# A change to a kernel

A Trainium2 kernel in raw Bass. Each change is traced through the code before it is run; then its result is given, and at the end why.

## The inputs

From the reference program:

~~~python
kernel_name = 'mk_adaln_d1_jaxref_r8_2eb056'
~~~

The reference program's inputs, by name, type and shape:

~~~text
L0_attn_x: float32 [2, 1024, 128]
L0_attn_W_dq: float32 [128, 32]
L0_attn_W_uq: float32 [32, 128]
L0_attn_W_dkv: float32 [128, 32]
L0_attn_W_uk: float32 [32, 128]
L0_attn_W_uv: float32 [32, 128]
L0_attn_W_o: float32 [128, 128]
L0_ffn_Wr1: float32 [128, 32]
L0_ffn_br1: float32 [32]
L0_ffn_Wr2: float32 [32, 8]
L0_ffn_br2: float32 [8]
L0_ffn_Ws1: float32 [128, 512]
L0_ffn_bs1: float32 [512]
L0_ffn_Ws2: float32 [512, 128]
L0_ffn_bs2: float32 [128]
L0_ffn_We1: float32 [8, 128, 512]
L0_ffn_be1: float32 [8, 512]
L0_ffn_We2: float32 [8, 512, 128]
L0_ffn_be2: float32 [8, 128]
L0_c: float32 [2, 128]
L0_wmod: float32 [128, 768]
~~~

## The kernel

This version passes the check below. Parts that the changes do not touch are left out, as marked.

~~~python
from contextlib import ExitStack
import concourse.bass as bass
from concourse import mybir
ALU = mybir.AluOpType
ACT = mybir.ActivationFunctionType
AX_X = mybir.AxisListType.X
F32 = mybir.dt.float32
BF16 = mybir.dt.bfloat16
U32 = mybir.dt.uint32
P = 128
LOWEST = -3.0e38
EPS = 1e-5
SLOTS = [0, 7, 1, 6, 2, 5, 3, 4]
HQ = 4
DK = 8
VW = 32
NEG_ROW = 96
CROSS = 72
def score_units():
    out = []
    for j in SLOTS:
        w = 1024 - P * j
        n = 1 if w > 512 else (2 if w > 256 else 4)
        pitch = 1024 // n if w > 256 or n == 1 else w
        out.append([(j, h, n, w, pitch) for h in range(0, HQ, n)])
    return out
def max_units():
    out = []
    for i in range(8):
        w = P * (i + 1)
        if w > 512:
            out += [(i, 0, 512, False, 0), (i, 512, w - 512, True, 1)]
        else:
            out.append((i, 0, w, True, 0))
    return out
def adaln_layer(nc, x, cT, wmod, wdqT, wdkvT, wuq, wuk, wuv, wo, wr1, br1, wr2, br2,
                ws1, ws2, bs2, we1, we2, be2, b1T, out):
    B, S, C = x.shape
    assert (B, S, C) == (2, 1024, 128)
    NT = B * S // P
    NE = we1.shape[0]
    FF = ws1.shape[1]
    NF = FF // P
    NQ = 16 // HQ
    T = B * NQ
    UNITS = score_units()
    NU = sum(len(u) for u in UNITS)
    UBASE = [sum(len(u) for u in UNITS[:s]) for s in range(9)]
    MAXU = [(h, *m) for h in range(HQ) for m in max_units()]
    NM = len(MAXU)
    AUX0 = NM + 1
    AUXN = NM + 3
    NLOAD = 12
    STEPS = 4
    with ExitStack() as ctx:
        def sb(name, shape, dt):
            return ctx.enter_context(nc.sbuf_tensor(name, shape, dt))
        def sem(name):
            return ctx.enter_context(nc.semaphore(name))
        sc = ctx.enter_context(nc.psum_tensor("sc", [P, 4, 512], F32))
        aux = ctx.enter_context(nc.psum_tensor("aux", [P, 2, 512], F32))
        oacc = ctx.enter_context(nc.psum_tensor("oacc", [P, 2, 512], F32))
# ... lines 63 to 75 left out
        ident = sb("ident", [P, P], F32)
        identb = sb("identb", [P, P], BF16)
        after = sb("after", [P, P], BF16)
        slab = sb("slab", [P, 512], F32)
# ... lines 80 to 84 left out
        gabs = sb("gabs", [P, 2, B, C], F32)
        gsgn = sb("gsgn", [P, 2, B, C], F32)
# ... lines 87 to 95 left out
        r1 = sb("r1", [P, 2, 512], F32)
        valt = sb("valt", [P, NT, C], F32)
        S1 = sb("S1", [P, 2, 2, HQ * S], BF16)
        S2 = sb("S2", [P, 2, 2, HQ * S], BF16)
        vb = sb("vb", [P, 2, 8, HQ, VW], F32)
        pr = sb("pr", [P, 2, HQ, S], F32)
        mxp = sb("mxp", [P, 2, HQ * 8, 2], F32)
        negm = sb("negm", [P, HQ * 8], F32)
        negr = sb("negr", [P, HQ * 8], F32)
        neg3 = sb("neg3", [P, 3, HQ * 8], BF16)
        negT = sb("negT", [96, P], BF16)
        osb = sb("osb", [P, 2, 512], F32)
        rden = sb("rden", [P, 2, 4, HQ], F32)
# ... lines 109 to 133 left out
        kd = nc.dram_tensor("k_parts", [T, HQ, 3, DK, S], BF16, kind="Internal").ap()
        qd = nc.dram_tensor("q_parts", [T, HQ, 3, DK, S], BF16, kind="Internal").ap()
        names = """x_in0 x_in1 w_in w2_in parts_out0 parts_out1 s1_in0 s1_in1 s2_in0 s2_in1 negrow y_out ew0 ew1
# ... lines 137 to 139 left out
            vb_ready pv_done o_done at_ready at_done pj_ready x2_done var2_ready std2_ready
# ... lines 141 to 146 left out
        s1_in = [s["s1_in0"], s["s1_in1"]]
        s2_in = [s["s2_in0"], s["s2_in1"]]
        ew = [s["ew0"], s["ew1"]]
        block = ctx.enter_context(nc.Block())
        QK = [(b, kq, half) for b in range(B) for kq in range(2) for half in range(2)]
        qk_bank = [sc[:, 2, :], sc[:, 3, :], oacc[:, 1, :]]
        @block.sync
        def _(sp):
# ... lines 155 to 162 left out
            def store_parts(b):
                for kq, dst in ((0, kd), (1, qd)):
                    for part in range(3):
                        done = 4 * b + 2 * kq + 2
                        sp.wait_ge((s["hi_ready"], s["mid_ready"], s["lo_ready"])[part], done)
                        sp.dma_start(
                            dst[NQ * b:NQ * b + NQ, :, part, :, :].rearrange("t h d n -> (t h) d n"),
                            parts[:, kq, part, b * S:(b + 1) * S]).then_inc(parts_out[b], 16)
            def load_s1(u, p):
                sp.wait_ge(parts_out[p], 96)
                sp.sem_inc(s["passed_s"], 1)
                kt = kd[bass.ds(NQ * p + u, 1)].rearrange("t h a d n -> (t h) a d n")
                qt = qd[bass.ds(NQ * p + u, 1)].rearrange("t h a d n -> (t h) a d n")
                for a in range(3):
                    sp.dma_start(S1[24 * a:24 * a + 24, p, 0, :].rearrange("r (h n) -> r h n", h=HQ),
                                 kt.rearrange("h b d n -> (b d) h n")).then_inc(s1_in[p], 16)
                    for b in range(3):
                        r = 24 * a + 8 * b
                        sp.dma_start(S1[r:r + 8, p, 1, :].rearrange("r (h n) -> r h n", h=HQ),
                                     qt[:, a, :, :].rearrange("h d n -> d h n")).then_inc(s1_in[p], 16)
            def copy_s2(p):
                for kq in range(2):
                    sp.dma_start(S2[0:CROSS, p, kq, :], S1[0:CROSS, p, kq, :]).then_inc(s2_in[p], 16)
            def neg_rows(p):
                sp.dma_start(S2[NEG_ROW:NEG_ROW + 3, p, 1, :].rearrange("r (s q) -> r s q", q=P),
                             negT[:, :]).then_inc(s["negrow"], 16)
            store_parts(0)
            load_s1(0, 0)
            sp.wait_ge(s1_in[0], 16 * NLOAD)
            sp.wait_ge(s["pad_ready"], 1)
            copy_s2(0)
            store_parts(1)
            load_s1(0, 1)
            sp.wait_ge(s["aux_free"], AUX0)
            neg_rows(0)
            def body(t, u, p, load, more):
                if load:
                    sp.wait_ge(s["aux_ready"], AUX0 + AUXN * t - 1)
                    sp.wait_ge(s2_in[p], 32 * u + 32)
                    load_s1(u + 1, p)
                if more:
                    sp.wait_ge(s1_in[1 - p], 16 * NLOAD * (u + p + 1))
                    sp.sem_inc(s["passed_s"], 1)
                    sp.wait_ge(s["score_ready"], NU * t + UBASE[1])
                    copy_s2(1 - p)
                    sp.wait_ge(s["aux_free"], AUX0 + AUXN * t + NM + 1)
                    neg_rows(1 - p)
            with sp.Fori(0, T // 2 - 1) as u:
                for p in range(2):
                    body(2 * u + p, u, p, True, True)
            body(T - 2, T // 2 - 1, 0, False, True)
            sp.wait_ge(s["score_ready"], NU * T)
            with sp.Fori(0, NE // 2) as u:
                for p in range(2):
                    e = 2 * u + p
                    sp.wait_ge(s["dn_ready"], STEPS * e + 1)
                    sp.sem_inc(s["passed_s"], 1)
# ... lines 220 to 231 left out
            def chained(ins):
                link[0] += 1
                ins.then_inc(s["chain_p"], 1)
                pool.wait_ge(s["chain_p"], link[0])
# ... lines 236 to 263 left out
            def split_max(v):
                pool.sem_inc(s["passed_p"], 1)
                pool.tensor_copy(neg3[:, 0, :], negm[:, :]).then_inc(s["chain_p"], 1)
                pool.wait_ge(s["chain_p"], v + 1)
                pool.tensor_tensor(negr[:, :], negm[:, :], neg3[:, 0, :], ALU.subtract).then_inc(s["chain_p"], 1)
                pool.wait_ge(s["chain_p"], v + 2)
                pool.sem_inc(s["passed_p"], 1)
                pool.tensor_copy(neg3[:, 1, :], negr[:, :]).then_inc(s["chain_p"], 1)
                pool.wait_ge(s["chain_p"], v + 3)
                pool.tensor_tensor(neg3[:, 2, :], negr[:, :], neg3[:, 1, :], ALU.subtract).then_inc(s["neg3_ready"], 1)
            def values(u, p):
                pool.wait_ge(s["v_done"], 4)
                src = valt[:, 8 * p:8 * p + 8, bass.ds(HQ * DK * u, HQ * DK)]
                pool.tensor_copy(vb[:, p, :, :, 0:DK],
                                 src.rearrange("p j (h d) -> p j h d", h=HQ)).then_inc(s["vb_ready"], 1)
# ... lines 279 to 282 left out
            def body(t, u, p):
                pool.wait_ge(s["pv_done"], 8 * t + 1)
                values(u + p, 1 - p)
                pool.wait_ge(s["negm_ready"], t + 2)
                split_max(base + 3 * t + 3)
# ... lines 288 to 301 left out
        def _(act):
            act.sem_inc(s["o_done"], 1)
# ... lines 304 to 308 left out
            def root(b):
                act.wait_ge(s["var_ready"], b + 1)
                act.activation(std[:, 8 * b:8 * b + 8], var[:, 8 * b:8 * b + 8], ACT.Sqrt).then_inc(s["std_ready"], 1)
            def h_out(g):
                act.wait_ge(s["xT_ready"], g + 1)
                if g == 0:
                    act.wait_ge(s["mod_done"], 1)
                act.activation(hT[:, 512 * g:512 * g + 512], sc[:, g % 2, :], ACT.Identity,
                               bias=modT[:, 0, g // 2:g // 2 + 1],
                               scale=scl[:, 0, g // 2:g // 2 + 1]).then_inc(s["hT_ready"], 1)
            def hi(n):
                b, kq, half = QK[n]
                act.wait_ge(s["qk_ready"], n + 1)
                act.activation(parts[:, kq, 0, b * S + 512 * half:b * S + 512 * half + 512], qk_bank[n % 3],
                               ACT.Copy).then_inc(s["hi_ready"], 1)
            def mid(n):
                b, kq, half = QK[n]
                act.wait_ge(s["r1_ready"], n + 1)
                act.activation(parts[:, kq, 1, b * S + 512 * half:b * S + 512 * half + 512], r1[:, n % 2, :],
                               ACT.Copy).then_inc(s["mid_ready"], 1)
            def v_out(g):
                act.wait_ge(s["v_ready"], g + 1)
                act.activation(
                    valt[:, 4 * g:4 * g + 4, :], aux[:, g % 2, :].rearrange("p (n c) -> p n c", n=4),
                    ACT.Copy).then_inc(s["v_done"], 1)
# ... lines 334 to 344 left out
            def exps(t, slot):
                for n, (j, h, nh, w, pitch) in enumerate(UNITS[slot]):
                    g = NU * t + UBASE[slot] + n
                    act.wait_ge(s["score_ready"], g + 1)
                    if n == 0:
                        if not isinstance(t, int) or 8 * t + slot > 1:
                            act.wait_ge(s["pv_done"], 8 * t + slot)
                    buf = (UBASE[slot] + n) % 2
                    src = sc[:, 2 * buf:2 * buf + 2, :].rearrange("p a c -> p (a c)")
                    src = src[:, 0:nh * pitch].rearrange("p (h c) -> p h c", h=nh)[:, :, 0:w]
                    act.activation(pr[:, slot % 2, h:h + nh, P * j:P * j + w], src, ACT.Exp,
                                   scale=float(DK) ** -0.5).then_inc(s["exp_done"], 1)
            def o_out(t, c, aux_before):
                act.wait_ge(s["pv_done"], 8 * t + 8 + c)
                if c == 0:
                    act.wait_ge(s["aux_ready"], aux_before)
                act.activation(osb[:, c, :], oacc[:, c, :], ACT.Copy).then_inc(s["o_done"], 1)
            exps(0, 0)
            def body(t, more):
                for slot in range(1, 8):
                    exps(t, slot)
                o_out(t, 0, AUX0 + AUXN * t)
                o_out(t, 1, None)
                if more:
                    exps(t + 1, 0)
            with act.Fori(0, T // 2 - 1) as u:
                for p in range(2):
                    body(2 * u + p, True)
            body(T - 2, True)
            body(T - 1, False)
            for g in range(4):
                act.wait_ge(s["at_ready"], g + 1)
                if g >= 2:
                    act.wait_ge(s["pj_ready"], g - 1)
                act.activation(aT[:, g % 2, :], sc[:, g, :], ACT.Copy).then_inc(s["at_done"], 1)
            act.wait_ge(s["var2_ready"], 1)
            act.activation(std[:, :], var[:, :], ACT.Sqrt).then_inc(s["std2_ready"], 1)
            for g in range(4):
                act.wait_ge(s["x2T_ready"], g + 1)
                act.activation(h2T[:, 512 * g:512 * g + 512], sc[:, g, :], ACT.Identity,
                               bias=modT[:, 3, g // 2:g // 2 + 1],
                               scale=scl[:, 1, g // 2:g // 2 + 1]).then_inc(s["h2T_ready"], 1)
                act.wait_ge(s["rt_ready"], g + 1)
                act.activation(r1T[0:32, 512 * g:512 * g + 512], aux[0:32, g % 2, :], ACT.Relu,
# ... lines 389 to 393 left out
            def silu(k, c, bias):
                for f in range(NF):
                    act.wait_ge(s["up_ready"], NF * k + f + 1)
                    if f == 0 and (not isinstance(k, int) or k >= 2):
                        act.wait_ge(s["dn_ready"], k - 1)
                    act.activation(sT[:, c % 2, f, 0:512], sc[:, f, :], ACT.Silu,
                                   bias=bias[:, f:f + 1]).then_inc(s["silu_done"], 1)
# ... lines 401 to 410 left out
        def _(dve):
            link = [0]
            def chained(ins):
                link[0] += 1
                ins.then_inc(s["chain_v"], 1)
                dve.wait_ge(s["chain_v"], link[0])
            def tile_stats(n):
                dve.bn_stats(stats[:, n, :], x_sb[:, n, :])
            def rstd(ns, wait):
                dve.wait_ge(*wait)
                chained(dve.reciprocal(rst[:, ns], std[:, ns]))
                chained(dve.tensor_tensor(nwt[:, ns], rst[:, ns], rst[:, ns], ALU.mult))
                chained(dve.tensor_tensor(nwt[:, ns], nwt[:, ns], var[:, ns], ALU.mult))
                chained(dve.tensor_scalar(nwt[:, ns], nwt[:, ns], -0.5, 1.5, ALU.mult, ALU.add))
                chained(dve.tensor_tensor(rst[:, ns], rst[:, ns], nwt[:, ns], ALU.mult))
            def aggregate(ns, done):
                ins = None
                for n in ns:
                    ins = dve.bn_stats(stats[:, n, :], x_sb[:, n, :])
                chained(ins)
                for n in ns:
                    ins = dve.bn_aggr(mv[:, n, :], stats[:, n, :])
                chained(ins)
                dve.tensor_scalar(var[:, ns[0]:ns[-1] + 1], mv[:, ns[0]:ns[-1] + 1, 1], EPS, None,
                                  ALU.add).then_inc(done, 1)
            def normalise(n, done):
                dve.tensor_scalar(xn[:, n, :], x_sb[:, n, :], mv[:, n, 0:1], rst[:, n:n + 1], ALU.subtract,
                                  ALU.mult).then_inc(done, 1)
# ... lines 439 to 463 left out
            def residue(n):
                b, kq, half = QK[n]
                dve.wait_ge(s["hi_ready"], n + 1)
                if n >= 2:
                    dve.wait_ge(s["lo_ready"], n - 1)
                dve.tensor_tensor(r1[:, n % 2, :], qk_bank[n % 3],
                                  parts[:, kq, 0, b * S + 512 * half:b * S + 512 * half + 512],
                                  ALU.subtract).then_inc(s["r1_ready"], 1)
# ... lines 472 to 480 left out
            def partial_maxima(a0, p):
                for k, (h, i, k0, w, diagonal, place) in enumerate(MAXU):
                    bank = aux[:, (a0[1] + k) % 2, 0:w]
                    at = mxp[:, p, 8 * h + i, place:place + 1]
                    dve.wait_ge(s["aux_ready"], a0[0] + k + 1)
                    if diagonal:
                        dve.sem_inc(s["passed_v"], 1)
                        ins = dve.tensor_tensor_reduce(bank, bank, slab[:, 512 - w:512], 1.0, LOWEST,
                                                       ALU.add, ALU.max, at)
                    else:
                        ins = dve.tensor_reduce(at, bank, AX_X, ALU.max)
                    ins.then_inc(s["aux_free"], 1)
                dve.wait_ge(s["aux_free"], a0[0] + NM)
            def maxima(p):
                dve.tensor_reduce(negm[:, :], mxp[:, p, :, :], AX_X, ALU.max, negate=True).then_inc(s["negm_ready"], 1)
            def neg_out(a, par):
                dve.wait_ge(s["aux_ready"], a + 1)
                dve.tensor_copy(negT[:, :], aux[0:96, par, 0:64].bitcast(BF16)).then_inc(s["aux_free"], 1)
            def attn_out(u, p, c, a, par, v):
                dve.wait_ge(s["aux_ready"], a + 1)
                ps = aux[:, par, :].rearrange("p (i h c) -> p i h c", i=4, h=HQ)
                dve.reciprocal(rden[:, c, :, :], ps[:, :, :, DK]).then_inc(s["chain_v"], 1)
                dve.wait_ge(s["chain_v"], v + 1)
                dst = attn[:, 8 * p + 4 * c:8 * p + 4 * c + 4, bass.ds(HQ * DK * u, HQ * DK)]
                dve.tensor_tensor(dst.rearrange("p i (h c) -> p i h c", h=HQ), ps[:, :, :, 0:DK],
                                  rden[:, c, :, :].unsqueeze(3).broadcast_to([P, 4, HQ, DK]),
                                  ALU.mult).then_inc(s["aux_free"], 1)
            dve.wait_ge(s["const_ready"], 5)
            partial_maxima((0, 0), 0)
            maxima(0)
            neg_out(NM, NM % 2)
            base = link[0]
            def body(t, u, p, more):
                a0 = AUX0 + AUXN * t
                par = (AUX0 + AUXN * p) % 2
                if more:
                    partial_maxima((a0, par), 1 - p)
                    dve.wait_ge(s["neg3_ready"], t + 1)
                    maxima(1 - p)
                    dve.wait_ge(s["negrow"], 16 * t + 16)
                    neg_out(a0 + NM, (par + NM) % 2)
                n = NM + 1 if more else 0
                for c in range(2):
                    attn_out(u, p, c, a0 + n + c, (par + n + c) % 2, base + 2 * t + c)
            with dve.Fori(0, T // 2 - 1) as u:
                for p in range(2):
                    body(2 * u + p, u, p, True)
            body(T - 2, T // 2 - 1, 0, True)
            body(T - 1, T // 2 - 1, 1, False)
            link[0] = base + 2 * T
            for g in range(4):
                dve.wait_ge(s["pj_ready"], g + 1)
                ins = dve.tensor_tensor(x_sb[:, 4 * g:4 * g + 4, :], oacc[:, g % 2, :].rearrange("p (n c) -> p n c", n=4),
                                        x_sb[:, 4 * g:4 * g + 4, :], ALU.add)
                ins.then_inc(s["x2_done"], 1)
            dve.wait_ge(s["x2_done"], 4)
            aggregate(list(range(NT)), s["var2_ready"])
            rstd(slice(0, NT), (s["std2_ready"], 1))
# ... lines 539 to 571 left out
            def down_bank(c):
                return oacc[:, c % 2, :].rearrange("p (n c) -> p n c", n=4)
# ... lines 574 to 603 left out
        def _(pe):
            pe.sem_inc(s["pv_done"], 1)
            pe.wait_ge(s["w_in"], 128)
# ... lines 607 to 620 left out
            def x_turn(g):
                if g >= 2:
                    pe.wait_ge(s["hT_ready"], g - 1)
                for i in range(4):
                    n = 4 * g + i
                    pe.wait_ge(s["xn_ready"], n + 1)
                    ins = pe.transpose(sc[:, g % 2, P * i:P * i + P], xn[:, n, :], ident[:, :])
                ins.then_inc(s["xT_ready"], 1)
            def project(n):
                b, kq, half = QK[n]
                pe.wait_ge(s["hT_ready"], 2 * b + half + 1)
                if n >= 3:
                    pe.wait_ge(s["r1_ready"], n - 2)
                pe.matmul(qk_bank[n % 3], wqkv[:, 1 - kq, :], hT[:, b * S + 512 * half:b * S + 512 * half + 512],
                          start=True, stop=True).then_inc(s["qk_ready"], 1)
            def project_v(g):
                if g >= 2:
                    pe.wait_ge(s["v_done"], g - 1)
                elif g == 1:
                    pe.wait_ge(s["mod_done"], 1)
                for i in range(4):
                    n = 4 * g + i
                    ins = pe.matmul(aux[:, g % 2, P * i:P * i + P], hT[:, P * n:P * n + P], wqkv[:, 2, :],
                                    start=True, stop=True)
                ins.then_inc(s["v_ready"], 1)
# ... lines 646 to 658 left out
            def max_scores(a0, par, p, units):
                for k in units:
                    h, i, k0, w, diagonal, place = MAXU[k]
                    a = a0 + k
                    if not isinstance(a, int) or a >= 2:
                        pe.wait_ge(s["aux_free"], a - 1)
                    ins = pe.matmul(aux[:, (par + k) % 2, 0:w], S1[0:CROSS, p, 1, S * h + P * i:S * h + P * i + P],
                                    S1[0:CROSS, p, 0, S * h + k0:S * h + k0 + w], start=True, stop=True)
                    ins.then_inc(s["aux_ready"], 1)
            def turn_max(a, par, n):
                pe.wait_ge(s["neg3_ready"], n)
                pe.wait_ge(s["aux_free"], a - 1)
                pe.transpose(aux[0:96, par, 0:64].bitcast(BF16), neg3[:, :, :].rearrange("p a c -> p (a c)"),
                             identb[:, :]).then_inc(s["aux_ready"], 1)
            def scores(t, slot, p):
                for n, (j, h0, nh, w, pitch) in enumerate(UNITS[slot]):
                    g = NU * t + UBASE[slot] + n
                    if not isinstance(g, int) or g >= 2:
                        pe.wait_ge(s["exp_done"], g - 1)
                    if slot == 0 and n == 0:
                        pe.wait_ge(s["negrow"], 16 * t + 16)
                    buf = (UBASE[slot] + n) % 2
                    dst = sc[:, 2 * buf:2 * buf + 2, :].rearrange("p a c -> p (a c)")
                    for k in range(nh):
                        h = h0 + k
                        for c in range(0, w, 512):
                            m = min(512, w - c)
                            q = S * h + P * j + c
                            pe.matmul(dst[:, pitch * k + c:pitch * k + c + m],
                                            S2[0:NEG_ROW + 3, p, 0, S * h + P * j:S * h + P * j + P],
                                            S2[0:NEG_ROW + 3, p, 1, q:q + m], start=True, stop=True)
                        ins = pe.matmul(dst[:, pitch * k:pitch * k + P], identb[:, :], after[:, :],
                                        start=False, stop=True, skip_group_check=True)
                    ins.then_inc(s["score_ready"], 1)
            def weigh(t, slot, p):
                j = SLOTS[slot]
                pe.wait_ge(s["exp_done"], NU * t + UBASE[slot + 1])
                if slot == 0:
                    pe.wait_ge(s["vb_ready"], t + 1)
                    pe.wait_ge(s["o_done"], 2 * t + 1)
                for c in range(2):
                    q0 = max(512 * c, P * j)
                    if q0 >= 512 * c + 512:
                        continue
                    for h in range(HQ):
                        ins = pe.matmul(oacc[VW * h:VW * h + VW, c, q0 - 512 * c:512], vb[:, p, j, h, :],
                                        pr[:, slot % 2, h, q0:512 * c + 512],
                                        start=(slot == 0), stop=(slot == (6 if c == 0 else 7)))
                ins.then_inc(s["pv_done"], 1)
            def turn_out(t, c, a, par):
                pe.wait_ge(s["o_done"], 2 * t + c + 2)
                pe.wait_ge(s["aux_free"], a - 1)
                for i in range(4):
                    ins = pe.transpose(aux[:, par, P * i:P * i + P], osb[:, c, P * i:P * i + P], ident[:, :])
                ins.then_inc(s["aux_ready"], 1)
            def body(t, u, p, more):
                a0 = AUX0 + AUXN * t
                par = (AUX0 + AUXN * p) % 2
                per = NM // 6
                for slot in range(1, 8):
                    scores(t, slot, p)
                    if slot == 7:
                        pass
                    if more and slot == 1:
                        pe.wait_ge(s1_in[1 - p], 16 * NLOAD * (u + p + 1))
                    if more and slot < 7:
                        max_scores(a0, par, 1 - p, range(per * (slot - 1), per * slot))
                    weigh(t, slot - 1, p)
                if more:
                    turn_max(a0 + NM, (par + NM) % 2, t + 2)
                weigh(t, 7, p)
                n = NM + 1 if more else 0
                for c in range(2):
                    turn_out(t, c, a0 + n + c, (par + n + c) % 2)
            def next_scores(t, u, p):
                pe.wait_ge(s2_in[1 - p], 32 * (u + p + 1))
                scores(t + 1, 0, 1 - p)
            pe.wait_ge(s["v_done"], 4)
            pe.wait_ge(s1_in[0], 16 * NLOAD)
            max_scores(0, 0, 0, range(NM))
            turn_max(NM, NM % 2, 1)
            pe.wait_ge(s2_in[0], 32)
            pe.wait_ge(s["r1_ready"], 8)
            scores(0, 0, 0)
            with pe.Fori(0, T // 2 - 1) as u:
                for p in range(2):
                    body(2 * u + p, u, p, True)
                    next_scores(2 * u + p, u, p)
            body(T - 2, T // 2 - 1, 0, True)
            next_scores(T - 2, T // 2 - 1, 0)
            body(T - 1, T // 2 - 1, 1, False)
            pe.wait_ge(s["exp_done"], NU * T)
            pe.wait_ge(s["aux_free"], AUX0 + AUXN * (T - 1) + 2)
            pe.wait_ge(s["wog_ready"], 1)
            for g in range(5):
                if g < 4:
                    for i in range(4):
                        n = 4 * g + i
                        ins = pe.transpose(sc[:, g, P * i:P * i + P], attn[:, n, :],
                                           ident[:, :])
                    ins.then_inc(s["at_ready"], 1)
                if g:
                    k = g - 1
                    pe.wait_ge(s["at_done"], k + 1)
                    if k >= 2:
                        pe.wait_ge(s["x2_done"], k - 1)
# ... lines 765 to 790 left out
            def up(k, c, w):
                for f in range(NF):
                    if not isinstance(k, int) or k >= 1:
                        pe.wait_ge(s["silu_done"], NF * k + f - NF + 1)
                    pe.matmul(sc[:, f, :], w[:, P * f:P * f + P], h2T[:, 512 * c:512 * c + 512],
                              start=True, stop=True).then_inc(s["up_ready"], 1)
# ... lines 797 to 822 left out
            def first_up(k, p):
                up(k, 0, wup[:, p, :])
# ... lines 825 to 828 left out
            def rest(k0, p):
                for c in range(1, STEPS):
                    up(k0 + c, c, wup[:, p, :])
                    down(k0 + c - 1, c - 1, wdn[:, p, :, :], False)
            def finish(k0, p, count):
                pe.wait_ge(ew[1 - p], count)
                first_up(k0 + STEPS, 1 - p)
                down(k0 + 3, 3, wdn[:, p, :, :], False)
# ... lines 837 to 846 left out
def kernel(**inputs):
# ... lines 848 to 853 left out
    NE, F = a["ffn_be1"].shape
# ... lines 855 to 864 left out
    for name, v in data.items():
        v = _np.ascontiguousarray(v)
        arrays[f"in_{name}"] = v
        args.append(nc.dram_tensor(f"in_{name}", v.shape, _mybir.dt.from_np(v.dtype), kind="ExternalInput").ap())
    out = nc.dram_tensor("out_y", a["attn_x"].shape, _mybir.dt.float32, kind="ExternalOutput").ap()
# ... lines 870 to 873 left out
~~~

## The check

Each version is built for the chip and then run in the instruction-level simulator with its race detector on. The run must end, and the outputs must be finite and agree with the reference within bounds. A version can fail by a data race, a semaphore race, a deadlock, NaN or inf, wrong values, a read of memory that it has not written, or a refusal by the build. The simulator fills memory that was never written with NaN and refuses most reads of bytes that still belong to an earlier tile. The race detector takes semaphore waits and drains, with what follows from them, as order. Queue order serves between TensorE's matmuls and transposes, except in the row-tile case below; on another engine it does not order a compute instruction's write after an earlier compute instruction's read, whatever the distance. It also counts as data races, when nothing orders them, two engines on one PSUM bank and 32-partition quadrant, reads included; two matmuls from different row tiles of one tiling mode into one bank and quadrant; and two Pool instructions in which different Q7 cores both read or both write the same 16 partitions, the cores being counted from each operand's start partition. A wait on an engine's compute instruction covers its earlier compute instructions. Most reads of SBUF or PSUM bytes last written under another tensor's name are refused, padding included.

## Change 1, to the kernel above

~~~diff
--- before.py
+++ after.py
@@ -33,6 +33,27 @@
         else:
             out.append((i, 0, w, True, 0))
     return out
+def pair_steps(q):
+    units = score_units()
+    return [(slot, n) for slot in (2 * q, 2 * q + 1) for n in range(len(units[slot]))]
+TURN = (1, 2, 3, 0)
+def aux_plan(nm, more, ahead):
+    plan = {}
+    for q in TURN:
+        steps = len(pair_steps(q))
+        units = []
+        if q in (1, 2) and more:
+            units = [("max", 1, nm // 2 + (q - 1) * nm // 4 + k) for k in range(nm // 4)]
+        if q in (3, 0) and ahead:
+            units = [("max", 2, (0 if q == 3 else nm // 4) + k) for k in range(nm // 4)]
+        n = len(units)
+        plan[q] = [units[n * i // steps:n * (i + 1) // steps] for i in range(steps)]
+    if more:
+        plan[3][TURN_STEP].append(("turn", 0, 0))
+        plan[0][3].append(("out", 0, 0))
+        plan[0][4].append(("out", 1, 0))
+    return plan
+TURN_STEP = 3
 def adaln_layer(nc, x, cT, wmod, wdqT, wdkvT, wuq, wuk, wuv, wo, wr1, br1, wr2, br2,
                 ws1, ws2, bs2, we1, we2, be2, b1T, out):
     B, S, C = x.shape
@@ -48,8 +69,12 @@
     UBASE = [sum(len(u) for u in UNITS[:s]) for s in range(9)]
     MAXU = [(h, *m) for h in range(HQ) for m in max_units()]
     NM = len(MAXU)
-    AUX0 = NM + 1
+    AUX0 = NM + NM // 2 + 1
     AUXN = NM + 3
+    FULL = aux_plan(NM, True, True)
+    NOT_AHEAD = aux_plan(NM, True, False)
+    TURNED = NM // 2 + sum(len(x) for x in FULL[3][:TURN_STEP]) + len(FULL[3][TURN_STEP]) - 1
+    FIRST = 4
     NLOAD = 12
     STEPS = 4
     with ExitStack() as ctx:
@@ -82,8 +107,6 @@
         modT = sb("modT", [P, 6, B], F32)
         scl = sb("scl", [P, 2, B], F32)
         gB = sb("gB", [P, 2, B, C], F32)
-        gabs = sb("gabs", [P, 2, B, C], F32)
-        gsgn = sb("gsgn", [P, 2, B, C], F32)
         wog = sb("wog", [P, B, C], F32)
         stats = sb("stats", [P, NT, 6], F32)
         mv = sb("mv", [P, NT, 2], F32)
@@ -93,18 +116,20 @@
         nwt = sb("nwt", [P, NT], F32)
         hT = sb("hT", [P, NT * P], F32)
         parts = sb("parts", [P, 2, 3, NT * P], BF16)
-        r1 = sb("r1", [P, 2, 512], F32)
         valt = sb("valt", [P, NT, C], F32)
         S1 = sb("S1", [P, 2, 2, HQ * S], BF16)
         S2 = sb("S2", [P, 2, 2, HQ * S], BF16)
         vb = sb("vb", [P, 2, 8, HQ, VW], F32)
         pr = sb("pr", [P, 2, HQ, S], F32)
+        prs = sb("prs", [P, HQ, 512], F32)
         mxp = sb("mxp", [P, 2, HQ * 8, 2], F32)
         negm = sb("negm", [P, HQ * 8], F32)
         negr = sb("negr", [P, HQ * 8], F32)
+        gsgn, gabs = (pr[:, 0, k, 0:2 * B * C].rearrange("p (k b c) -> p k b c", k=2, b=B) for k in range(2))
         neg3 = sb("neg3", [P, 3, HQ * 8], BF16)
         negT = sb("negT", [96, P], BF16)
         osb = sb("osb", [P, 2, 512], F32)
+        r1 = osb
         rden = sb("rden", [P, 2, 4, HQ], F32)
         attn = sb("attn", [P, NT, C], F32)
         xn = attn
@@ -137,7 +162,7 @@
             const_ready pad_ready chain_v chain_p chain_a cs_ready csb_ready comp_ready wqkv_ready mod_ready mod_done
             var_ready std_ready xn_ready xT_ready hT_ready qk_ready hi_ready r1_ready mid_ready lo_ready
             v_ready v_done aux_ready aux_free negm_ready neg3_ready score_ready exp_done
-            vb_ready pv_done o_done at_ready at_done pj_ready x2_done var2_ready std2_ready
+            vb_ready pv_done o_done out_turned at_ready at_done pj_ready x2_done var2_ready std2_ready
             xn2_ready x2T_ready h2T_ready rt_ready r1T_ready lg_ready ge_ready gx_ready gp_ready wgt_ready wt_ready
             wT_ready up_ready silu_done dn_ready acc_done cur_ready y_ready wog_ready
             passed_v passed_s passed_p""".split()
@@ -193,24 +218,26 @@
             copy_s2(0)
             store_parts(1)
             load_s1(0, 1)
-            sp.wait_ge(s["aux_free"], AUX0)
+            sp.wait_ge(s["aux_free"], NM + FIRST + 1)
             neg_rows(0)
-            def body(t, u, p, load, more):
+            sp.wait_ge(s2_in[0], 32)
+            load_s1(1, 0)
+            def body(t, u, p, load, whole=True):
+                sp.wait_ge(s1_in[1 - p], 16 * NLOAD * (u + p + 1))
+                sp.sem_inc(s["passed_s"], 1)
+                sp.wait_ge(s["score_ready"], NU * t + UBASE[2])
+                copy_s2(1 - p)
+                sp.wait_ge(s["aux_free"], AUX0 + AUXN * t + (TURNED if whole else NM // 2) + 1)
+                neg_rows(1 - p)
                 if load:
-                    sp.wait_ge(s["aux_ready"], AUX0 + AUXN * t - 1)
-                    sp.wait_ge(s2_in[p], 32 * u + 32)
-                    load_s1(u + 1, p)
-                if more:
-                    sp.wait_ge(s1_in[1 - p], 16 * NLOAD * (u + p + 1))
-                    sp.sem_inc(s["passed_s"], 1)
-                    sp.wait_ge(s["score_ready"], NU * t + UBASE[1])
-                    copy_s2(1 - p)
-                    sp.wait_ge(s["aux_free"], AUX0 + AUXN * t + NM + 1)
-                    neg_rows(1 - p)
-            with sp.Fori(0, T // 2 - 1) as u:
+                    sp.wait_ge(s2_in[1 - p], 32 * (u + p + 1))
+                    load_s1(u + 1 + p, 1 - p)
+            with sp.Fori(0, T // 2 - 2) as u:
                 for p in range(2):
-                    body(2 * u + p, u, p, True, True)
-            body(T - 2, T // 2 - 1, 0, False, True)
+                    body(2 * u + p, u, p, True)
+            body(T - 4, T // 2 - 2, 0, True)
+            body(T - 3, T // 2 - 2, 1, False)
+            body(T - 2, T // 2 - 1, 0, False, whole=False)
             sp.wait_ge(s["score_ready"], NU * T)
             with sp.Fori(0, NE // 2) as u:
                 for p in range(2):
@@ -342,36 +369,45 @@
                 mid(4 * b + 3)
                 v_out(2 * b)
                 v_out(2 * b + 1)
-            def exps(t, slot):
-                for n, (j, h, nh, w, pitch) in enumerate(UNITS[slot]):
+            def exps(t, q, steps):
+                for slot, n in steps:
+                    j, h, nh, w, pitch = UNITS[slot][n]
                     g = NU * t + UBASE[slot] + n
+                    if n == 0:
+                        used = 8 * t + (2 * q + 1 if slot % 2 else 2 * q - 2)
+                        if not isinstance(t, int) or used > 1:
+                            act.wait_ge(s["pv_done"], used)
                     act.wait_ge(s["score_ready"], g + 1)
-                    if n == 0:
-                        if not isinstance(t, int) or 8 * t + slot > 1:
-                            act.wait_ge(s["pv_done"], 8 * t + slot)
                     buf = (UBASE[slot] + n) % 2
                     src = sc[:, 2 * buf:2 * buf + 2, :].rearrange("p a c -> p (a c)")
                     src = src[:, 0:nh * pitch].rearrange("p (h c) -> p h c", h=nh)[:, :, 0:w]
-                    act.activation(pr[:, slot % 2, h:h + nh, P * j:P * j + w], src, ACT.Exp,
-                                   scale=float(DK) ** -0.5).then_inc(s["exp_done"], 1)
-            def o_out(t, c, aux_before):
+                    if slot % 2:
+                        dst = prs[:, h:h + nh, P * j - 512:P * j - 512 + w]
+                    else:
+                        dst = pr[:, q % 2, h:h + nh, P * j:P * j + w]
+                    act.activation(dst, src, ACT.Exp, scale=float(DK) ** -0.5).then_inc(s["exp_done"], 1)
+            def o_out(t, c):
                 act.wait_ge(s["pv_done"], 8 * t + 8 + c)
-                if c == 0:
-                    act.wait_ge(s["aux_ready"], aux_before)
+                if not isinstance(t, int) or t >= 1:
+                    act.wait_ge(s["out_turned"], 2 * t - 1 + c)
                 act.activation(osb[:, c, :], oacc[:, c, :], ACT.Copy).then_inc(s["o_done"], 1)
-            exps(0, 0)
-            def body(t, more):
-                for slot in range(1, 8):
-                    exps(t, slot)
-                o_out(t, 0, AUX0 + AUXN * t)
-                o_out(t, 1, None)
-                if more:
-                    exps(t + 1, 0)
+            exps(0, 0, pair_steps(0))
+            def body(t, last=False):
+                for q in (1, 2, 3):
+                    exps(t, q, pair_steps(q))
+                if not last:
+                    exps(t + 1, 0, pair_steps(0)[0:2])
+                o_out(t, 0)
+                if not last:
+                    exps(t + 1, 0, pair_steps(0)[2:3])
+                o_out(t, 1)
+                if not last:
+                    exps(t + 1, 0, pair_steps(0)[3:])
             with act.Fori(0, T // 2 - 1) as u:
                 for p in range(2):
-                    body(2 * u + p, True)
-            body(T - 2, True)
-            body(T - 1, False)
+                    body(2 * u + p)
+            body(T - 2)
+            body(T - 1, last=True)
             for g in range(4):
                 act.wait_ge(s["at_ready"], g + 1)
                 if g >= 2:
@@ -478,27 +514,28 @@
                 normalise(n, s["xn_ready"])
             for n in range(4, 8):
                 residue(n)
-            def partial_maxima(a0, p):
-                for k, (h, i, k0, w, diagonal, place) in enumerate(MAXU):
-                    bank = aux[:, (a0[1] + k) % 2, 0:w]
-                    at = mxp[:, p, 8 * h + i, place:place + 1]
-                    dve.wait_ge(s["aux_ready"], a0[0] + k + 1)
-                    if diagonal:
-                        dve.sem_inc(s["passed_v"], 1)
-                        ins = dve.tensor_tensor_reduce(bank, bank, slab[:, 512 - w:512], 1.0, LOWEST,
-                                                       ALU.add, ALU.max, at)
-                    else:
-                        ins = dve.tensor_reduce(at, bank, AX_X, ALU.max)
-                    ins.then_inc(s["aux_free"], 1)
-                dve.wait_ge(s["aux_free"], a0[0] + NM)
-            def maxima(p):
+            def bank(a):
+                return aux[:, a % 2, :]
+            def max_unit(k, a, par, p):
+                h, i, k0, w, diagonal, place = MAXU[k]
+                src = bank(par)[:, 0:w]
+                at = mxp[:, p, 8 * h + i, place:place + 1]
+                dve.wait_ge(s["aux_ready"], a + 1)
+                if diagonal:
+                    dve.sem_inc(s["passed_v"], 1)
+                    ins = dve.tensor_tensor_reduce(src, src, slab[:, 512 - w:512], 1.0, LOWEST, ALU.add, ALU.max, at)
+                else:
+                    ins = dve.tensor_reduce(at, src, AX_X, ALU.max)
+                ins.then_inc(s["aux_free"], 1)
+            def maxima(p, a):
+                dve.wait_ge(s["aux_free"], a)
                 dve.tensor_reduce(negm[:, :], mxp[:, p, :, :], AX_X, ALU.max, negate=True).then_inc(s["negm_ready"], 1)
             def neg_out(a, par):
                 dve.wait_ge(s["aux_ready"], a + 1)
-                dve.tensor_copy(negT[:, :], aux[0:96, par, 0:64].bitcast(BF16)).then_inc(s["aux_free"], 1)
+                dve.tensor_copy(negT[:, :], bank(par)[0:96, 0:64].bitcast(BF16)).then_inc(s["aux_free"], 1)
             def attn_out(u, p, c, a, par, v):
                 dve.wait_ge(s["aux_ready"], a + 1)
-                ps = aux[:, par, :].rearrange("p (i h c) -> p i h c", i=4, h=HQ)
+                ps = bank(par).rearrange("p (i h c) -> p i h c", i=4, h=HQ)
                 dve.reciprocal(rden[:, c, :, :], ps[:, :, :, DK]).then_inc(s["chain_v"], 1)
                 dve.wait_ge(s["chain_v"], v + 1)
                 dst = attn[:, 8 * p + 4 * c:8 * p + 4 * c + 4, bass.ds(HQ * DK * u, HQ * DK)]
@@ -506,27 +543,39 @@
                                   rden[:, c, :, :].unsqueeze(3).broadcast_to([P, 4, HQ, DK]),
                                   ALU.mult).then_inc(s["aux_free"], 1)
             dve.wait_ge(s["const_ready"], 5)
-            partial_maxima((0, 0), 0)
-            maxima(0)
-            neg_out(NM, NM % 2)
+            for k in range(NM):
+                max_unit(k, k, k, 0)
+            maxima(0, NM)
+            for k in range(FIRST):
+                max_unit(k, NM + k, NM + k, 1)
+            neg_out(NM + FIRST, NM + FIRST)
+            for k in range(FIRST, NM // 2):
+                max_unit(k, NM + 1 + k, NM + 1 + k, 1)
             base = link[0]
-            def body(t, u, p, more):
+            def body(t, u, p, plan):
+                a = 0
                 a0 = AUX0 + AUXN * t
-                par = (AUX0 + AUXN * p) % 2
-                if more:
-                    partial_maxima((a0, par), 1 - p)
-                    dve.wait_ge(s["neg3_ready"], t + 1)
-                    maxima(1 - p)
-                    dve.wait_ge(s["negrow"], 16 * t + 16)
-                    neg_out(a0 + NM, (par + NM) % 2)
-                n = NM + 1 if more else 0
-                for c in range(2):
-                    attn_out(u, p, c, a0 + n + c, (par + n + c) % 2, base + 2 * t + c)
+                par = AUX0 + AUXN * p
+                for q in TURN:
+                    for kind, k, unit in [x for step in plan[q] for x in step]:
+                        if kind == "max":
+                            max_unit(unit, a0 + a, par + a, (p + k) % 2)
+                        elif kind == "turn":
+                            dve.wait_ge(s["negrow"], 16 * t + 16)
+                            neg_out(a0 + a, par + a)
+                        else:
+                            attn_out(u, p, k, a0 + a, par + a, base + 2 * t + k)
+                        a += 1
+                    if q == 2:
+                        dve.wait_ge(s["neg3_ready"], t + 1)
+                        maxima(1 - p, a0 + a)
+                return a
             with dve.Fori(0, T // 2 - 1) as u:
                 for p in range(2):
-                    body(2 * u + p, u, p, True)
-            body(T - 2, T // 2 - 1, 0, True)
-            body(T - 1, T // 2 - 1, 1, False)
+                    body(2 * u + p, u, p, FULL)
+            a = AUX0 + AUXN * (T - 2) + body(T - 2, T // 2 - 1, 0, NOT_AHEAD)
+            for c in range(2):
+                attn_out(T // 2 - 1, 1, c, a + c, a + c, base + 2 * (T - 1) + c)
             link[0] = base + 2 * T
             for g in range(4):
                 dve.wait_ge(s["pj_ready"], g + 1)
@@ -656,99 +705,116 @@
                 project(n)
             project_v(2)
             project_v(3)
-            def max_scores(a0, par, p, units):
-                for k in units:
-                    h, i, k0, w, diagonal, place = MAXU[k]
-                    a = a0 + k
-                    if not isinstance(a, int) or a >= 2:
-                        pe.wait_ge(s["aux_free"], a - 1)
-                    ins = pe.matmul(aux[:, (par + k) % 2, 0:w], S1[0:CROSS, p, 1, S * h + P * i:S * h + P * i + P],
-                                    S1[0:CROSS, p, 0, S * h + k0:S * h + k0 + w], start=True, stop=True)
-                    ins.then_inc(s["aux_ready"], 1)
+            def max_scores(k, a, par, p):
+                h, i, k0, w, diagonal, place = MAXU[k]
+                if not isinstance(a, int) or a >= 2:
+                    pe.wait_ge(s["aux_free"], a - 1)
+                pe.matmul(aux[:, par % 2, 0:w], S1[0:CROSS, p, 1, S * h + P * i:S * h + P * i + P],
+                          S1[0:CROSS, p, 0, S * h + k0:S * h + k0 + w], start=True, stop=True).then_inc(s["aux_ready"], 1)
             def turn_max(a, par, n):
                 pe.wait_ge(s["neg3_ready"], n)
                 pe.wait_ge(s["aux_free"], a - 1)
-                pe.transpose(aux[0:96, par, 0:64].bitcast(BF16), neg3[:, :, :].rearrange("p a c -> p (a c)"),
+                pe.transpose(aux[0:96, par % 2, 0:64].bitcast(BF16), neg3[:, :, :].rearrange("p a c -> p (a c)"),
                              identb[:, :]).then_inc(s["aux_ready"], 1)
-            def scores(t, slot, p):
-                for n, (j, h0, nh, w, pitch) in enumerate(UNITS[slot]):
-                    g = NU * t + UBASE[slot] + n
-                    if not isinstance(g, int) or g >= 2:
-                        pe.wait_ge(s["exp_done"], g - 1)
-                    if slot == 0 and n == 0:
-                        pe.wait_ge(s["negrow"], 16 * t + 16)
-                    buf = (UBASE[slot] + n) % 2
-                    dst = sc[:, 2 * buf:2 * buf + 2, :].rearrange("p a c -> p (a c)")
-                    for k in range(nh):
-                        h = h0 + k
-                        for c in range(0, w, 512):
-                            m = min(512, w - c)
-                            q = S * h + P * j + c
-                            pe.matmul(dst[:, pitch * k + c:pitch * k + c + m],
-                                            S2[0:NEG_ROW + 3, p, 0, S * h + P * j:S * h + P * j + P],
-                                            S2[0:NEG_ROW + 3, p, 1, q:q + m], start=True, stop=True)
-                        ins = pe.matmul(dst[:, pitch * k:pitch * k + P], identb[:, :], after[:, :],
-                                        start=False, stop=True, skip_group_check=True)
-                    ins.then_inc(s["score_ready"], 1)
-            def weigh(t, slot, p):
+            def score_unit(t, slot, n, p):
+                j, h0, nh, w, pitch = UNITS[slot][n]
+                g = NU * t + UBASE[slot] + n
+                if not isinstance(g, int) or g >= 2:
+                    pe.wait_ge(s["exp_done"], g - 1)
+                if slot == 0 and n == 0:
+                    pe.wait_ge(s["negrow"], 16 * t + 16)
+                buf = (UBASE[slot] + n) % 2
+                dst = sc[:, 2 * buf:2 * buf + 2, :].rearrange("p a c -> p (a c)")
+                for k in range(nh):
+                    h = h0 + k
+                    for c in range(0, w, 512):
+                        m = min(512, w - c)
+                        q = S * h + P * j + c
+                        pe.matmul(dst[:, pitch * k + c:pitch * k + c + m],
+                                  S2[0:NEG_ROW + 3, p, 0, S * h + P * j:S * h + P * j + P],
+                                  S2[0:NEG_ROW + 3, p, 1, q:q + m], start=True, stop=True)
+                    ins = pe.matmul(dst[:, pitch * k:pitch * k + P], identb[:, :], after[:, :],
+                                    start=False, stop=True, skip_group_check=True)
+                ins.then_inc(s["score_ready"], 1)
+            def weigh(t, slot, c, p):
                 j = SLOTS[slot]
-                pe.wait_ge(s["exp_done"], NU * t + UBASE[slot + 1])
-                if slot == 0:
+                q0 = max(512 * c, P * j)
+                if c == 0 or slot % 2:
+                    pe.wait_ge(s["exp_done"], NU * t + UBASE[slot + 1])
+                if slot == 0 and c == 0:
                     pe.wait_ge(s["vb_ready"], t + 1)
                     pe.wait_ge(s["o_done"], 2 * t + 1)
-                for c in range(2):
-                    q0 = max(512 * c, P * j)
-                    if q0 >= 512 * c + 512:
-                        continue
-                    for h in range(HQ):
-                        ins = pe.matmul(oacc[VW * h:VW * h + VW, c, q0 - 512 * c:512], vb[:, p, j, h, :],
-                                        pr[:, slot % 2, h, q0:512 * c + 512],
-                                        start=(slot == 0), stop=(slot == (6 if c == 0 else 7)))
-                ins.then_inc(s["pv_done"], 1)
+                for h in range(HQ):
+                    if slot % 2:
+                        src = prs[:, h, q0 - 512:512]
+                    else:
+                        src = pr[:, slot // 2 % 2, h, q0:512 * c + 512]
+                    ins = pe.matmul(oacc[VW * h:VW * h + VW, c, q0 - 512 * c:512], vb[:, p, j, h, :], src,
+                                    start=(slot == 0), stop=(slot == (6 if c == 0 else 7)))
+                if c == 1:
+                    ins.then_inc(s["pv_done"], 1)
             def turn_out(t, c, a, par):
                 pe.wait_ge(s["o_done"], 2 * t + c + 2)
                 pe.wait_ge(s["aux_free"], a - 1)
                 for i in range(4):
-                    ins = pe.transpose(aux[:, par, P * i:P * i + P], osb[:, c, P * i:P * i + P], ident[:, :])
+                    ins = pe.transpose(aux[:, par % 2, P * i:P * i + P], osb[:, c, P * i:P * i + P], ident[:, :])
                 ins.then_inc(s["aux_ready"], 1)
-            def body(t, u, p, more):
+                pe.sem_inc(s["out_turned"], 1)
+            def weigh_pair(t, q, p, step):
+                if step < 2:
+                    weigh(t, 2 * q, step, p)
+                if step == 1:
+                    weigh(t, 2 * q + 1, 1, p)
+            def body(t, u, p, plan, more):
+                a = 0
                 a0 = AUX0 + AUXN * t
-                par = (AUX0 + AUXN * p) % 2
-                per = NM // 6
-                for slot in range(1, 8):
-                    scores(t, slot, p)
-                    if slot == 7:
-                        pass
-                    if more and slot == 1:
-                        pe.wait_ge(s1_in[1 - p], 16 * NLOAD * (u + p + 1))
-                    if more and slot < 7:
-                        max_scores(a0, par, 1 - p, range(per * (slot - 1), per * slot))
-                    weigh(t, slot - 1, p)
-                if more:
-                    turn_max(a0 + NM, (par + NM) % 2, t + 2)
-                weigh(t, 7, p)
-                n = NM + 1 if more else 0
-                for c in range(2):
-                    turn_out(t, c, a0 + n + c, (par + n + c) % 2)
-            def next_scores(t, u, p):
-                pe.wait_ge(s2_in[1 - p], 32 * (u + p + 1))
-                scores(t + 1, 0, 1 - p)
+                par = AUX0 + AUXN * p
+                for q in TURN if more else (1, 2, 3):
+                    at = (t + 1, 1 - p) if q == 0 else (t, p)
+                    if q == 0:
+                        pe.wait_ge(s2_in[1 - p], 32 * (u + p + 1))
+                    if q == 3 and plan is FULL:
+                        pe.wait_ge(s1_in[p], 16 * NLOAD * (u + 2))
+                    for step, (slot, n) in enumerate(pair_steps(q)):
+                        score_unit(at[0], slot, n, at[1])
+                        weigh_pair(t, (q - 1) % 4, p, step)
+                        for kind, k, unit in plan[q][step] if plan else ():
+                            if kind == "max":
+                                max_scores(unit, a0 + a, par + a, (p + k) % 2)
+                            elif kind == "turn":
+                                turn_max(a0 + a, par + a, t + 2)
+                            else:
+                                turn_out(t, k, a0 + a, par + a)
+                            a += 1
+                return a
             pe.wait_ge(s["v_done"], 4)
             pe.wait_ge(s1_in[0], 16 * NLOAD)
-            max_scores(0, 0, 0, range(NM))
-            turn_max(NM, NM % 2, 1)
+            for k in range(NM):
+                max_scores(k, k, k, 0)
+            pe.wait_ge(s1_in[1], 16 * NLOAD)
+            for k in range(FIRST):
+                max_scores(k, NM + k, NM + k, 1)
+            turn_max(NM + FIRST, NM + FIRST, 1)
+            for k in range(FIRST, NM // 4):
+                max_scores(k, NM + 1 + k, NM + 1 + k, 1)
             pe.wait_ge(s2_in[0], 32)
             pe.wait_ge(s["r1_ready"], 8)
-            scores(0, 0, 0)
+            per = NM // 4 // len(pair_steps(0))
+            for step, (slot, n) in enumerate(pair_steps(0)):
+                score_unit(0, slot, n, 0)
+                for k in range(NM // 4 + per * step, NM // 4 + per * step + per):
+                    max_scores(k, NM + 1 + k, NM + 1 + k, 1)
             with pe.Fori(0, T // 2 - 1) as u:
                 for p in range(2):
-                    body(2 * u + p, u, p, True)
-                    next_scores(2 * u + p, u, p)
-            body(T - 2, T // 2 - 1, 0, True)
-            next_scores(T - 2, T // 2 - 1, 0)
-            body(T - 1, T // 2 - 1, 1, False)
+                    body(2 * u + p, u, p, FULL, True)
+            a = AUX0 + AUXN * (T - 2) + body(T - 2, T // 2 - 1, 0, NOT_AHEAD, True)
+            body(T - 1, T // 2 - 1, 1, None, False)
+            for step in range(2):
+                weigh_pair(T - 1, 3, 1, step)
+            for c in range(2):
+                turn_out(T - 1, c, a + c, a + c)
             pe.wait_ge(s["exp_done"], NU * T)
-            pe.wait_ge(s["aux_free"], AUX0 + AUXN * (T - 1) + 2)
+            pe.wait_ge(s["aux_free"], a + 2)
             pe.wait_ge(s["wog_ready"], 1)
             for g in range(5):
                 if g < 4:
~~~

### Trace

1. The hunks, in the diff's order.
 - `pair_steps`, `TURN`, `aux_plan`, `TURN_STEP`: a static plan that spreads aux-bank work over score steps.
 - Constants: `AUX0 = NM + NM // 2 + 1`, `FULL`, `NOT_AHEAD`, `TURNED`, `FIRST = 4`.
 - Buffers: own `gabs`, `gsgn` and `r1` removed, `prs` added; `gsgn, gabs` become views of `pr`, and `r1 = osb`.
 - Semaphore `out_turned` added.
 - sync: S1 loads moved ahead by one task; new thresholds on `aux_free` and `score_ready`.
 - act: `exps` by pairs, odd slots into `prs`; `o_out` waits on `out_turned`.
 - vector: `partial_maxima` split into `max_unit`; new prologue and plan-driven body.
 - tensor: `max_scores` per unit, `score_unit`, `weigh` per half, `weigh_pair`, new prologue, body and tail.

2. Constants. `max_units()` gives one unit for each of i=0..3 and two for each of i=4..7, so 12; times HQ=4, `NM` = 48. Units per slot: j=0: 4, j=7: 1, j=1: 4, j=6: 1, j=2: 4, j=5: 2, j=3: 4, j=4: 2. `UBASE` = 0,4,5,9,10,14,16,20,22 and `NU` = 22. `pair_steps` has 5, 5, 6, 6 steps for q=0..3. `AUX0` = 48+24+1 = 73 and `AUXN` = 51. T = 8.

3. Does the full plan hold 51 items? q1: 12 units (24..35) over 5 steps as 2,2,3,2,3. q2: 12 (36..47) over 6 steps. q3: 12 (0..11) plus the turn. q0: 12 (12..23) plus two outs. The sum is 48+1+2 = 51 = `AUXN`. The plan uses `n * i // steps`, which loses nothing to rounding. Appending `plan[0][4]` is in range for 5 steps. The body counts agree.

4. Space. `prs` adds 4·512·4 = 8192 bytes per partition. Removed: `gabs` 2048, `gsgn` 2048, `r1` 4096, in all 8192. Net growth is zero.

5. The aliases. `pr` is defined before the line that views it, and `2*B*C` = 512 fits in the 1024 columns. The writer and readers of `gsgn` and `gabs` are in left-out lines, so whether ACT's first exp into `pr[:, 0, ...]` is ordered after them cannot be read here; no guess is made. `r1 = osb`: `residue` writes it with `n % 2`. The first `o_out` write to `osb` needs `pv_done` 8, and PE starts its scores only after `r1_ready` 8; the `mid` reads are on ACT, and the other reader, behind `lo_ready`, is left out.

6. sync prologue. `sp.wait_ge(s["aux_free"], NM + FIRST + 1)` is 53: items 0..47, units 48..51 and the turn at 52. That also covers every PE read of S1[0] by the first 48 matmuls, so `load_s1(1, 0)` overwrites S1[0] after its readers, and after the S2 copy through `s2_in[0]` ≥ 32. This closes.

7. mxp and negm reuse. In body t `maxima(1 - p, ...)` reads mxp[1-p]; its next writer is q3 of body t+1. In between, vector waits `neg3_ready` ≥ t+2, which follows Pool's use of that maxima's result. So the write is ordered after the read. The rewrite of `neg3` follows `neg_out`, whose `aux_ready` wait covers the transpose that read it. Both hold.

8. Vector prologue, counted by `aux` index. `for k in range(NM): max_unit(k, k, k, 0)` takes 0..47. `range(FIRST)` takes 48..51. `neg_out(NM + FIRST, ...)` takes 52. `for k in range(FIRST, NM // 2): max_unit(k, NM + 1 + k, ...)` runs k=4..23 and takes 53..72. That is 73 items, equal to `AUX0`. The last two, k=22 and k=23, wait `aux_ready` ≥ 72 and ≥ 73.

9. Tensor prologue, counted the same way. `range(NM)` gives 0..47. `range(FIRST)` gives 48..51. `turn_max(NM + FIRST, ...)` gives 52. `range(FIRST, NM // 4)` runs k=4..11 and gives 53..60. Then `per = NM // 4 // len(pair_steps(0))` is 12 // 5 = 2. The loop over 5 steps runs `range(NM // 4 + per * step, NM // 4 + per * step + per)`: k = 12,13; 14,15; 16,17; 18,19; 20,21. These are items 61..70. Units 22 and 23, items 71 and 72, are never issued. The total of `aux_ready` increments is 48+4+1+8+10 = 71 against 73 on vector.

10. Can PE continue and supply the missing counts by accident? Body 0 begins with q=1, step 0: `score_unit(0, 2, 0, 0)` has g=5 and waits `exp_done` ≥ 4, which ACT meets: `exps(0, 0, ...)` has `used` = -2 and 1, so no `pv_done` wait, and the scores 0..4 are issued. `weigh_pair(0, 0, 0, 0)` waits `exp_done` ≥ 4, `vb_ready` ≥ 1 and `o_done` ≥ 1, the last given by `act.sem_inc(s["o_done"], 1)`. Then comes the first planned unit: `max_scores(24, a0 + 0, ...)` with a0 = 73. In the loop u is a register value, so `pe.wait_ge(s["aux_free"], a - 1)` is emitted: `aux_free` ≥ 72.

11. State at that point. Vector has consumed items 0..70 and raised `aux_free` to 71. Its next instruction is `max_unit(22, 71, 71, 1)`, with `dve.wait_ge(s["aux_ready"], a + 1)` = 72. `aux_ready` stands at 71 and the next increment is the very matmul that PE holds behind `aux_free` ≥ 72. Each is short by one and each waits for the other.

12. Is there another source of either semaphore? In the printed lines only `max_scores`, `turn_max` and `turn_out` increment `aux_ready`, all on PE. `aux_free` comes only from `max_unit`, `neg_out` and `attn_out`, all on vector. The earlier numbering started at 0 and ended at `AUX0 = NM + 1` exactly, with `aux_ready` and `aux_free` used as absolute counts, so no left-out increment is hidden in that total. The cycle closes with no way out.

13. Neighbours. sync in its first trip does `copy_s2(1)` after `score_ready` ≥ 5, then waits `aux_free` ≥ 73 + `TURNED` + 1 and stays there. ACT handles the slot-2 unit already issued, then waits for the next score. Pool in its first body needs `pv_done` ≥ 1, which the initial `pe.sem_inc` meets, then `negm_ready` ≥ 2, which vector never reaches. All engines stop.

14. `out_turned`. `pe.sem_inc(s["out_turned"], 1)` is a separate instruction after the transposes, and the Trainium skill's PSUM page warns that an increment by the sequencer alone is not a completion signal. Does ACT then overwrite `osb` early? `o_out(t, c)` also waits `pv_done` 8t+8+c, an increment attached to weigh matmuls issued after the transposes of task t-1, and a wait on an engine's compute instruction covers its earlier compute instructions. That closes it, and it lies beyond the stall anyway.

15. Earlier races in the part that does run. Aux bank parity is a % 2 on both engines, with `aux_free` ≥ a-1 before each reuse of a bank. Scores in sc[2..3] follow `r1_ready` ≥ 8. The max reads of S1[1] follow `s1_in[1]` ≥ 192. Only the unseen use of `gabs` and `gsgn` beside the first exps remains open.

16. Weighing. The shortfall of two units, caused by 12 // 5 = 2 in `per`, is certain on every schedule and stops the kernel in the first attention task. The alias of `pr` is only a possible earlier race, resting on lines not shown. The forecast is that the run never ends: PE waits for `aux_free` 72 and vector for `aux_ready` 72.

Verdict before the run: it deadlocks (chance of passing: 2 in 100).

### Result

The version deadlocked.

~~~text
DeadlockException: Deadlock detected!
simulate(): machine quiescent with 9 timeline(s) still parked — deadlock:
  Core 0: DVE waits for PE, PE waits for DVE.
  The program has branches, so an instruction said to be still to come may never run.
  Core 0: DVE is stuck at I-1557 (TensorReduce, kernel.py:528): aux_ready (Sem137) is 71 and must be >= 72. PE I-2807 (Matmult, kernel.py:712) would add 1, but PE is stuck at it; 130 more instructions would add to it.
  Core 0: PE is stuck at I-2807 (Matmult, kernel.py:712): aux_free (Sem138) is 71 and must be >= 72. DVE I-1557 (TensorReduce, kernel.py:528) would add 1, but DVE is stuck at it; 132 more instructions would add to it.
  Core 0: SP is stuck at I-161 (DMACopy, kernel.py:212): aux_free (Sem138) is 71 and must be >= 106. DVE I-1557 (TensorReduce, kernel.py:528) would add 1, but DVE is stuck at it; 132 more instructions would add to it.
  Core 0: ACT is stuck at I-630 (Activation, kernel.py:388): score_ready (Sem141) is 6 and must be >= 7. PE I-2788 (Matmult, kernel.py:736) adds 1 on each pass of its loop, and PE is stuck in that loop at I-2807; 82 more instructions would add to it.
  Core 0: PL is stuck at I-417 (EventSemaphore, just before kernel.py:293): negm_ready (Sem139) is 1 and must be >= 2. DVE I-1686 (TensorReduce, kernel.py:532)
~~~

## Trying a fix

Steps 9 to 11 of the trace found it: `per = NM // 4 // len(pair_steps(0))` drops units 22 and 23, so DVE's TensorReduce waits for `aux_ready` 72 at 71 and PE's Matmult I-2807 for `aux_free` 72 at 71. The tensor prologue must issue all 73 items.

~~~diff
--- before.py
+++ after.py
@@ -800,8 +800,8 @@
             pe.wait_ge(s2_in[0], 32)
             pe.wait_ge(s["r1_ready"], 8)
-            per = NM // 4 // len(pair_steps(0))
+            steps = len(pair_steps(0))
             for step, (slot, n) in enumerate(pair_steps(0)):
                 score_unit(0, slot, n, 0)
-                for k in range(NM // 4 + per * step, NM // 4 + per * step + per):
+                for k in range(NM // 4 * (steps + step) // steps, NM // 4 * (steps + step + 1) // steps):
                     max_scores(k, NM + 1 + k, NM + 1 + k, 1)
             with pe.Fori(0, T // 2 - 1) as u:
~~~

The bounds become 12, 14, 16, 19, 21, 24, so units 12 to 23 are each issued once and both engines reach item 73. Full bodies count 51 items on each side and the short one 27, with matching bank parity. No space is added. The risk is a fault behind the stall: the views `gsgn` and `gabs` inside `pr`, whose uses are left out, likely end before the first exponentials, but that cannot be read. Chance of passing: 77 in 100.

The patched version stopped with an error in the simulator.

~~~text
ValueError: sem-ge-reg wait on semaphore #146 (out_turned) compares with register Activation_tmp_728 = -1, which the hardware reads as unsigned 4294967295. A wait value must be between 0 and 2147483647.
~~~

### A second try, on top of the first

The first cause was right: the deadlock is gone, and a fault that it hid now shows. The message names a wait on `out_turned` against an Activation register holding -1. In `o_out`, change 1 wrote `act.wait_ge(s["out_turned"], 2 * t - 1 + c)`. The guard `t >= 1` is applied only to an int. In `with act.Fori(0, T // 2 - 1) as u`, t is the register value `2 * u + p`, so at u=0, p=0, c=0 the wait is emitted with 0 - 1 + 0 = -1. A count that starts higher, with unchanged meaning, is a repair. As with `o_done` and `pv_done`, one initial increment does this: after turn c of task t-1 the count is 1 + 2(t-1) + c + 1 = 2t + c. The other register waits printed for ACT reach no lower than 0: `used` is 8t for slot 2, and 8(t+1) - 2 for the next task.

~~~diff
--- before.py
+++ after.py
@@ -390,5 +390,5 @@
                 act.wait_ge(s["pv_done"], 8 * t + 8 + c)
                 if not isinstance(t, int) or t >= 1:
-                    act.wait_ge(s["out_turned"], 2 * t - 1 + c)
+                    act.wait_ge(s["out_turned"], 2 * t + c)
                 act.activation(osb[:, c, :], oacc[:, c, :], ACT.Copy).then_inc(s["o_done"], 1)
             exps(0, 0, pair_steps(0))
@@ -653,4 +653,5 @@
         def _(pe):
             pe.sem_inc(s["pv_done"], 1)
+            pe.sem_inc(s["out_turned"], 1)
             pe.wait_ge(s["w_in"], 128)
             for k in range(3):
~~~

At task 0 the waits become 0 and 1, both met by the initial increment; at later tasks each still asks for the same turn of the task before. All increments of `out_turned` are on PE, so those beyond a wait's count follow the counted ones. The first `osb` hand-over is now reached, and later tasks are untested: a race there, or one from the views in `pr`, could still show, though the recounted waits close. Chance of passing: 77 in 100.

The patched version passed the check.

The pass confirms that the two patches together cure both faults in the simulator; it was not run on a chip. It proves neither hunk alone, nor that the wait on `out_turned` is needed beside `pv_done`. No overlap and no part of the change is given up. The second try's claim about the printed ACT waits could not be read from the printed lines alone, since in `silu` the lowest `k - 1` for a register k rests on callers left out; the passing run met no negative wait value.

## Why change 1 failed

The rule that decides the stall comes from the code: with absolute counts, the engine that fills the aux banks and the engine that empties them must handle equally many items. Before the change nothing could be lost: both prologues ran over all `NM` units, and `per = NM // 6` was 48 // 6 = 8 exactly. A chip would hang too, since every increment that could meet either wait lies at or behind one of the two stuck instructions; not run on a chip.

The run after the first patch showed a second fault. Its rule comes from the message: a wait value held in a register is read as unsigned, so a value below 0 becomes one that the count does not reach. A Python guard on an int cannot skip the first trip of a register loop; the lowest value over all trips has to be checked. Before the change `o_out` waited for `aux_ready` at `AUX0 + AUXN * t`, which is positive at task 0.

The trace in hindsight. The forecast was right, and for the real cause. Steps 8 to 11 decided it. Step 13's parked engines also match: `score_ready` 6 against 7, `negm_ready` 1 against 2, and sync's 73 + 32 + 1 = 106. What the trace missed is the second fault: step 14 weighed the order that `out_turned` gives, but did not evaluate its wait value at task 0. Step 5's doubt about the `gabs` and `gsgn` views rests on left-out lines; the patched version raises no race there in the simulator.

To carry over. When a loop shared between a producing and a consuming engine is spread over steps, add up the units each side handles; a floor division such as 12 // 5 drops the remainder, and waits on absolute semaphore counts can then stall. Evaluate each register-held wait value on the first trip too, since an int guard does not skip it there.
